# A change to a kernel

A Trainium2 kernel in raw Bass for eight cores. Each change is traced through the code before it is run; then its result is given, and at the end why.

## The inputs

From the reference program:

~~~python
kernel_name = 'mk_prb_d2_jaxref_r8_24f289'
~~~

The reference program's inputs, by name, type and shape, before any split over the cores:

~~~text
L0_attn_x: float32 [16, 512, 128]
L0_attn_Q: float32 [64, 128, 16]
L0_attn_K: float32 [64, 128, 16]
L0_attn_V: float32 [64, 128, 16]
L0_attn_W: float32 [128, 64, 16]
L0_ffn_w_gate: int32 [384, 128]
L0_ffn_w_up: int32 [384, 128]
L0_ffn_w_down: int32 [128, 384]
L1_attn_Wq: float32 [128, 128]
L1_attn_Wv: float32 [128, 128]
L1_attn_Wo: float32 [128, 128]
L1_attn_bo: float32 [128]
L1_ffn_router_w: float32 [8, 128]
L1_ffn_w_gate: float32 [8, 256, 128]
L1_ffn_w_up: float32 [8, 256, 128]
L1_ffn_w_down: float32 [8, 128, 256]
~~~

## The kernel

This version passes the check below. Parts that the changes do not touch are left out, as marked.

~~~python
from contextlib import ExitStack
import numpy as np
import concourse.bass as bass
from concourse import mybir
F32 = mybir.dt.float32
F16 = mybir.dt.float16
BF16 = mybir.dt.bfloat16
I32 = mybir.dt.int32
ALU = mybir.AluOpType
ACT = mybir.ActivationFunctionType
AX_X = mybir.AxisListType.X
P = 128
CORES = 8
ALL_BATCH, SEQ, D = 16, 512, 128
BATCH = ALL_BATCH // CORES
# ... lines 16 to 19 left out
NPAIR = H // 2
UNITS = BATCH * NPAIR
# ... lines 22 to 62 left out
def wait(eng, sem, value):
    if value > 0:
        eng.wait_ge(sem, value)
# ... lines 66 to 124 left out
def program(nc, c):
# ... lines 126 to 129 left out
    with nc.Block() as block:
        @block.sync
        def _(sp):
            w.load_first(sp)
            for u in range(UNITS):
# ... lines 135 to 138 left out
        def _(pe):
# ... lines 140 to 147 left out
            pe.wait_ge(at0.exp_done, 3 * 2 * UNITS)
            ffn.tensor_gate_up(pe, 0, 0)
            w.wait_constants(pe)
            pe.wait_ge(at0.pT_copied, 3 * 2 * UNITS)
# ... lines 152 to 158 left out
            at1.tensor_maxima(pe, 6, at1.AHEAD)
            at1.tensor(pe)
            experts.tensor_gate_up(pe, 0, 0)
            at1.turn_sums(pe, "after", at1.LAST - 1)
            at1.tensor_last_values(pe)
            experts.tensor_gate_up(pe, 0, 1)
            at1.turn_sums(pe, "after", at1.LAST)
            for u in expert_units:
                if u > 0:
                    for k in range(NFH):
                        experts.tensor_gate_up(pe, u, k)
                        if u == 1 and k == 0:
                            at1.turn_mixed(pe, "after")
                    if u == 1:
                        at1.project_out(pe, "after")
                    experts.tensor_down(pe, u - 1)
            experts.tensor_down_last(pe, expert_units[-1])
        @block.scalar
        def _(act):
            w.load_quarter(act, 0)
            w.high_half(act)
            norm0.first_high(act)
            at0.scalar_first(act)
            at0.scalar_units(act)
            at0.copy_values(act, at0.last)
            beside.scalar(act, UNITS - 1, 1)
            at0.scalar_turn_last(act)
            ffn.scalar_tanh(act, 0, 0)
            ffn.scalar_tanh(act, 0, 1)
            ffn.scalar_tanh(act, 0, 2)
            at0.y_high(act, at0.last)
            at1.scalar(act)
            at1.copy_y(act, at1.LAST - 1)
            experts.scalar_silu(act, 0, 0)
            at1.copy_y(act, at1.LAST)
            experts.scalar_silu(act, 0, 1)
            for u in expert_units:
                if u > 0:
                    for k in range(NFH):
                        experts.scalar_silu(act, u, k)
                        if u == 1 and k == 0:
                            at1.scalar_last_out(act)
                for k in range(NFH):
                    experts.scalar_high(act, u, k)
        @block.vector
        def _(dve):
            norm0.statistics(dve, 0, w.x_landed, 16)
            norm0.normalise(dve, 0)
            w.low_half(dve)
            norm0.first_low(dve)
            at0.vector_first(dve)
            at0.vector_units(dve)
            at0.add(dve, at0.last - 1)
            at1.vector_maxima(dve, range(0, 4))
            ffn.vector_multiply(dve, 0, 0)
            at1.vector_maxima(dve, range(4, 6))
            ffn.vector_multiply(dve, 0, 1)
            ffn.vector_multiply(dve, 0, 2)
            at0.y_low(dve, at0.last)
            at1.vector_maxima(dve, range(6, at1.AHEAD))
            at1.vector(dve)
            at1.take_sums(dve, "after", at1.LAST - 1)
            experts.vector_multiply(dve, 0, 0)
            at1.take_sums(dve, "after", at1.LAST)
            experts.vector_multiply(dve, 0, 1)
            for u in expert_units:
                if u > 0:
                    for k in range(NFH):
                        experts.vector_multiply(dve, u, k)
                    if u == expert_units[-1]:
                        for k in range(NFH):
                            experts.low(dve, u, k)
                    if u == 1:
                        at1.add(dve, "after", BATCH - 1)
                    experts.vector_mix(dve, u - 1, at1.spare_emptied, x_added)
            experts.vector_mix(dve, BATCH * E - 1, at1.spare_emptied, x_added)
        @block.gpsimd
        def _(pool):
            w.constants(pool)
            at1.clear(pool)
# ... lines 239 to 245 stand in the diff
                ffn.gpsimd_gate(pool, 0, k)
            for k in range(NHID):
                ffn.gpsimd_high(pool, 0, k)
                ffn.low(pool, 0, k)
            at1.gpsimd(pool)
            for u in expert_units[:-1]:
                for k in range(NFH):
                    experts.low(pool, u, k)
def gpsimd_behind(pool, c, g):
    w, norm0, norm1, beside, at1 = c.weights, c.norm0, c.norm1, c.beside, c.attention1
    if g == 0:
        w.split(pool, 2, 3)
        w.high(pool, 3)
    elif g == 1:
        w.low(pool, 3)
        w.high(pool, 4)
    elif g == 2:
        w.low(pool, 4)
        w.high(pool, 5)
    elif g == 3:
        w.low(pool, 5)
        w.scale_ffn(pool)
    elif g == 4:
        norm0.normalise(pool, 1, range(0, 3))
    elif g == 5:
        norm0.normalise(pool, 1, range(3, NB))
        w.high(pool, 6)
    elif g == 6:
        w.low(pool, 6)
        w.high(pool, 7)
    elif g == 7:
        w.low(pool, 7)
        w.split(pool, 8, 10)
    elif g == 8:
        w.split_piece(pool, 0)
        w.piece_high(pool, 1)
    elif g == 9:
        w.piece_low(pool, 1)
        w.split_piece(pool, 2)
    elif g in (10, 12, 14):
        k = (g - 10) // 2
        beside.raise_gate(pool, k)
        w.piece_high(pool, 3 + k)
    elif g in (11, 13, 15):
        k = (g - 11) // 2
        beside.split_hidden(pool, k)
        w.piece_low(pool, 3 + k)
    elif g == 16:
        w.split_piece(pool, 6)
        w.piece_high(pool, 7)
    elif g == 17:
        w.piece_low(pool, 7)
        w.split_piece(pool, 8)
    elif g == 18:
        w.split_piece(pool, 9)
        w.piece_high(pool, 10)
    elif g == 19:
        w.piece_low(pool, 10)
        w.split_piece(pool, 11)
    elif g == 21:
        norm1.newton(pool, 0)
    elif g == 22:
        norm1.normalise(pool, 0, range(0, 3))
    elif g == 23:
        norm1.normalise(pool, 0, range(3, NB))
    elif g == 24:
        w.wait_constants(pool)
        at1.add_bias(pool, 0, range(0, 2))
    elif g == 25:
        at1.add_bias(pool, 0, range(2, NB))
    elif g == 26:
        pool.wait_ge(at1.cleared, 2)
        pool.wait_ge(beside.queries_taken, 1)
        at1.turn_parts(pool, 0, H, at1.rotating, 0)
    elif g == 27:
        at1.add_parts(pool, 0, H, at1.rotating, 0)
    elif g == 28:
        at1.take_rest(pool, 0, H, at1.rotating, 0, at1.rotated_ready)
    elif g == 29:
        at1.copy_strip(pool, 0, 0, NG - 1)
    elif g == 30:
        at1.copy_strip(pool, 0, NG - 1, 1)
class Weights:
    QUARTER = H // 4 * 2 * DQ
    def __init__(self, nc, c, ctx, layer0):
        def sb(name, shape, dt=F32):
            return layer0.enter_context(nc.sbuf_tensor(f"loaded_{name}", shape, dt))
        def sem(name):
            return ctx.enter_context(nc.semaphore(f"w_{name}"))
# ... lines 335 to 340 left out
        self.x_landed = [sem(f"x_landed{t}") for t in range(NT - NB + 1)]
        self.loaded = {n: sem(f"{n}_loaded") for n in ("qk0", "qk1", "qk2", "qk3", "v", "w", "ffn", "layer1", "moe0", "moe1",
                                                       "moe2", "moe3", "moe_down0", "moe_down1",
                                                       "constants")}
        self.hi_done, self.first_split = sem("hi_done"), sem("first_split")
        self.pool_hi, self.pool_scaled, self.split_done = sem("pool_hi"), sem("pool_scaled"), sem("split_done")
        self.piece_made, self.piece_split = sem("piece_made"), sem("piece_split")
        self.ident_ready = sem("ident_ready")
# ... lines 349 to 466 left out
class Norm:
    NEWTON = 3
    ROOT = 4 + 1
    def __init__(self, nc, c, ctx, name, banks, newton=3):
        def sb(n, shape):
            return ctx.enter_context(nc.sbuf_tensor(f"{name}_{n}", shape, F32))
        def sem(n):
            return ctx.enter_context(nc.semaphore(f"{name}_{n}"))
# ... lines 475 to 481 left out
        self.chain, self.normed_ready, self.turned, self.hi_done, self.lo_done, self.first_turned, self.first_hi = map(
            sem, ("chain", "normed_ready", "turned", "hi_done", "lo_done", "first_turned", "first_hi"))
# ... lines 484 to 538 left out
    def normalise(self, eng, b, tiles=range(NB)):
        c = self.c
        means, _, rstd, _, _ = self.of(b)
        eng.wait_ge(self.chain, self.steps * (b + 1))
        for t in tiles:
            eng.tensor_scalar(self.normed[b][:, t, :], c.x[:, b * NB + t, :], means[:, t:t + 1],
                                   rstd[:, t:t + 1], ALU.subtract, ALU.mult).then_inc(self.normed_ready, 1)
    def halves(self):
        half = SEQ // 2
        return [(slice(n * half, (n + 1) * half), self.half_bank[n][:, 0:half]) for n in range(2)]
    def first_turn(self, pe):
        for t in range(NB):
            n, at = divmod(t, NB // 2)
            pe.wait_ge(self.normed_ready, t + 1)
            mm = pe.transpose(self.half_bank[n][:, at * P:(at + 1) * P], self.normed[0][:, t, :], self.c.ident[:, :])
            if t == NB // 2 - 1:
                mm.then_inc(self.first_turned, 1)
        mm.then_inc(self.turned, 1)
    def first_high(self, act):
        (first, first_bank), (second, second_bank) = self.halves()
        act.wait_ge(self.first_turned, 1)
        act.activation(self.c.xT[0][:, first], first_bank, ACT.Copy).then_inc(self.first_hi, 1)
        act.wait_ge(self.turned, 1)
        act.activation(self.c.xT[0][:, second], second_bank, ACT.Copy).then_inc(self.hi_done, 1)
    def first_low(self, dve):
        (first, first_bank), (second, second_bank) = self.halves()
        dve.wait_ge(self.first_hi, 1)
        dve.tensor_tensor(self.c.xT[1][:, first], first_bank, self.c.xT[0][:, first], ALU.subtract)
        dve.wait_ge(self.hi_done, 1)
        dve.tensor_tensor(self.c.xT[1][:, second], second_bank, self.c.xT[0][:, second], ALU.subtract
                          ).then_inc(self.lo_done, 1)
    def turn(self, pe, b):
        pe.wait_ge(self.normed_ready, NB * (b + 1))
        for t in range(NB):
            mm = pe.transpose(self.bank[b][:, t * P:(t + 1) * P], self.normed[b][:, t, :], self.c.ident[:, :])
        return mm
    def high_half(self, act, b, turned, count):
        act.wait_ge(turned, count)
        act.activation(self.c.xT[0][:, b * SEQ:(b + 1) * SEQ], self.bank[b], ACT.Copy).then_inc(self.hi_done, 1)
    def low_half(self, dve, b, done):
        at = slice(b * SEQ, (b + 1) * SEQ)
        dve.wait_ge(self.hi_done, b + 1)
        dve.tensor_tensor(self.c.xT[1][:, at], self.bank[b], self.c.xT[0][:, at], ALU.subtract).then_inc(done, 1)
class Unit:
    def __init__(self, number):
        self.number, self.batch, self.pair = number, number // NPAIR, number % NPAIR
    def __add__(self, n):
        return Unit(self.number + n)
    def __sub__(self, n):
        return Unit(self.number - n)
def exists(unit):
    return 0 <= unit.number < UNITS
class Attention0:
    SHARE = ((3,), (2, 0), (1,))
    TURNS = (((0, 0),), ((1, 0), (3, 3 * P)), ((2, 0),))
    MOVES = 4
    def __init__(self, nc, c, ctx, memory):
        def sb(n, shape, dt=F32):
            return memory.enter_context(nc.sbuf_tensor(f"at0_{n}", shape, dt))
        def sem(n):
            return ctx.enter_context(nc.semaphore(f"at0_{n}"))
        self.c = c
        self.first, self.last = Unit(0), Unit(UNITS - 1)
        self.halves = [sb(f"halves{j}", [P, 2, SEQ], F16) for j in range(2)]
        self.query = [sb(f"query{j}", [P, SEQ], F16) for j in range(2)]
        self.key = [sb(f"key{j}", [P, 2, SEQ], F16) for j in range(2)]
        self.prob = [[sb(f"prob{j}_{i}", [P, (i + 1) * P]) for i in range(NB)] for j in range(2)]
        self.probT = [[sb(f"probT{j}_{k}", [P, SEQ - k * P]) for k in range(NB)] for j in range(2)]
        self.neg_max, self.total, self.inv_total = (
            [sb(f"{n}{j}", [P, NB]) for j in range(2)] for n in ("neg_max", "total", "inv_total"))
        self.val = sb("val", [P, NB, 2 * DQ])
        self.yT = [sb(f"yT_{n}", [P, SEQ], F16) for n in ("hi", "lo")]
        self.first_bank = [[c.banks(n)[0:DQ, :] for n in pair] for pair in ((0, 6), (7, 5))]
        self.mix_bank = c.banks(1)
        s_bank = [c.banks(2 + n) for n in range(3)]
        self.pT_bank = [c.banks(5 + n) for n in range(3)]
        self.place = {3: s_bank[0][:, 0:4 * P], 2: s_bank[1][:, 0:3 * P], 0: s_bank[1][:, 3 * P:4 * P],
                      1: s_bank[2][:, 0:2 * P]}
        self.qk_ready, self.val_ready, self.s_ready, self.pT_ready, self.y_ready, self.z_ready = map(
            sem, ("qk_ready", "val_ready", "s_ready", "pT_ready", "y_ready", "z_ready"))
        self.hi_done, self.exp_done, self.pT_copied, self.val_copied, self.y_hi_done = map(
            sem, ("hi_done", "exp_done", "pT_copied", "val_copied", "y_hi_done"))
        self.max_done, self.lo_done, self.sums_inverted, self.prob_ready, self.y_lo_done, self.z_added = map(
            sem, ("max_done", "lo_done", "sums_inverted", "prob_ready", "y_lo_done", "z_added"))
        self.first_ready, self.first_hi, self.first_lo = map(sem, ("first_ready", "first_hi", "first_lo"))
        self.moved = [sem(f"moved{j}") for j in range(2)]
    def qk_bank(self, unit, j):
        g = 2 * unit.number + j
        return self.c.banks(1 if g == 2 else 0)
    def xT(self, n, unit, at, size):
        first = unit.batch * SEQ + at
        return self.c.xT[n][:, first:first + size]
    def project_qk(self, pe, unit, j):
        c, head = self.c, 2 * unit.pair + j
        u = unit.number
        g = 2 * u + j
        if unit.pair == 0 and j == 0:
            pe.wait_ge(c.norm0.lo_done, unit.batch + 1)
        if unit.batch == 0 and head % 4 == 0:
            if head == 0:
                pe.wait_ge(c.weights.first_split, 1)
            else:
                c.weights.wait_split(pe, f"qk{head // 4}")
        if u == 0:
            for bank, rows in zip(self.first_bank[j], (slice(0, DQ), slice(DQ, P))):
                for n, (a, b) in enumerate(HALVES):
                    mm = pe.matmul(bank, c.QK[a][:, head, rows], self.xT(b, unit, 0, SEQ), start=n == 0, stop=n == 2)
                mm.then_inc(self.first_ready, 1)
            return
        if g >= 4:
            pe.wait_ge(self.lo_done, g - 2)
        for n, (a, b) in enumerate(HALVES):
            mm = pe.matmul(self.qk_bank(unit, j), c.QK[a][:, head, :], self.xT(b, unit, 0, SEQ),
                           start=n == 0, stop=n == 2)
        mm.then_inc(self.qk_ready, 1)
    def project_values(self, pe, unit):
        c, u = self.c, unit.number
        if u == 0:
            c.weights.wait_split(pe, "v")
            pe.wait_ge(self.lo_done, 1)
        wait(pe, self.y_lo_done, u)
        for t in range(NB):
            for n, (a, b) in enumerate(HALVES):
                mm = pe.matmul(self.mix_bank[:, t * P:(t + 1) * P], self.xT(a, unit, t * P, P),
                               c.VT[b][:, unit.pair * 2 * DQ:(unit.pair + 1) * 2 * DQ], start=n == 0, stop=n == 2)
        mm.then_inc(self.val_ready, 1)
    def scores(self, pe, unit, j):
        u = unit.number
        g = 2 * u + j
        if u == 0:
            pe.wait_ge(self.first_lo, 2 * j + 2)
            (q_hi, q_lo), (k_hi, k_lo) = (self.first_halves(2 * j + n) for n in range(2))
            products = [(q_hi, k_hi), (q_hi, k_lo), (q_lo, k_hi)]
        else:
            pe.wait_ge(self.moved[j], 16 * self.MOVES * u)
            products = [(self.query[j], self.key[j][:, n]) for n in range(2)]
        for k, blocks in enumerate(self.SHARE):
            wait(pe, self.exp_done, 3 * (g - 1) + k + 1)
            for i in blocks:
                for n, (query, key) in enumerate(products):
                    mm = pe.matmul(self.place[i], query[:, i * P:(i + 1) * P], key[:, 0:(i + 1) * P],
                                   start=n == 0, stop=n == len(products) - 1)
            mm.then_inc(self.s_ready, 1)
    def turn(self, pe, unit, j, k):
        g = 2 * unit.number + j
        bank, keys = self.pT_bank[k], self.TURNS[k]
        pe.wait_ge(self.prob_ready, g + 1)
        wait(pe, self.pT_copied, 3 * (g - 1) + k + 1)
        if bank is self.pT_bank[2]:
            self.c.beside.wait_left(pe, (unit.number, j))
        for kb, at in keys:
            for i in range(kb, NB):
                mm = pe.transpose(bank[:, at + (i - kb) * P:at + (i - kb + 1) * P],
                                  self.prob[j][i][:, kb * P:(kb + 1) * P], self.c.ident[:, :])
        mm.then_inc(self.pT_ready, 1)
    def weigh_values(self, pe, unit):
        u = unit.number
        pe.wait_ge(self.pT_copied, 6 * u + 6)
        pe.wait_ge(self.val_copied, u + 1)
        wait(pe, self.z_added, u)
        for kb in range(NB):
            for j in range(2):
                mm = pe.matmul(self.mix_bank[j * DQ:(j + 1) * DQ, kb * P:SEQ], self.val[:, kb, j * DQ:(j + 1) * DQ],
                               self.probT[j][kb][:, :], start=kb == 0, stop=kb == NB - 1)
        mm.then_inc(self.y_ready, 1)
    def project_out(self, pe, unit):
        c, u = self.c, unit.number
        if u == 0:
            c.weights.wait_split(pe, "w")
        pe.wait_ge(self.y_lo_done, u + 1)
        pe.wait_ge(self.val_copied, min(u + 2, UNITS))
        for t in range(NB):
            for n, (a, w) in enumerate(HALVES):
                mm = pe.matmul(self.mix_bank[:, t * P:(t + 1) * P], self.yT[a][:, t * P:(t + 1) * P],
                               c.W[w][:, unit.pair, :], start=n == 0, stop=n == 2)
        mm.then_inc(self.z_ready, 1)
    def tensor_first(self, pe):
        self.project_qk(pe, self.first, 0)
        self.project_qk(pe, self.first, 1)
    def tensor_units(self, pe):
        for u in range(UNITS):
            unit = Unit(u)
            self.scores(pe, unit, 0)
            if u == 0:
                self.project_qk(pe, self.first + 1, 0)
            if exists(unit - 2):
                self.project_out(pe, unit - 2)
            if exists(unit - 1):
                for k in range(len(self.TURNS)):
                    self.turn(pe, unit - 1, 1, k)
            if exists(unit + 1):
                self.project_qk(pe, unit + 1, 1)
            self.scores(pe, unit, 1)
            self.c.beside.tensor(pe, u, 0)
            if exists(unit - 1):
                self.weigh_values(pe, unit - 1)
            else:
                self.project_values(pe, unit)
            for k in range(len(self.TURNS)):
                self.turn(pe, unit, 0, k)
            if exists(unit + 2):
                self.project_qk(pe, unit + 2, 0)
            if exists(unit - 1):
                self.project_values(pe, unit)
            self.c.beside.tensor(pe, u, 1)
    def tensor_turn_last(self, pe):
        for k in range(len(self.TURNS)):
            self.turn(pe, self.last, 1, k)
    def first_halves(self, n):
        j, is_key = divmod(n, 2)
        query, key, halves = self.query[j][0:DQ, :], self.key[j][0:DQ, :, :], self.halves[j][0:DQ, :, :]
        return (key[:, 0], key[:, 1]) if is_key else (query, halves[:, 1])
    def first_high(self, act, n):
        act.wait_ge(self.first_ready, n + 1)
        act.activation(self.first_halves(n)[0], self.first_bank[n // 2][n % 2], ACT.Copy, scale=QK_SCALE
                       ).then_inc(self.first_hi, 1)
    def qk_high(self, act, unit, j):
        u = unit.number
        act.wait_ge(self.qk_ready, 2 * u + j - 1)
        wait(act, self.moved[j], 16 * self.MOVES * (u - 1))
        act.activation(self.halves[j][:, 0, :], self.qk_bank(unit, j), ACT.Copy, scale=QK_SCALE
                       ).then_inc(self.hi_done, 1)
    def exponentials(self, act, unit, j, k):
        g = 2 * unit.number + j
        wait(act, self.pT_ready, 3 * (g - 1))
        act.wait_ge(self.max_done, 3 * g + k + 1)
        for i in self.SHARE[k]:
            op = act.activation(self.prob[j][i][:, :], self.place[i], ACT.Exp, bias=self.neg_max[j][:, i:i + 1],
                                scale=-1.0, accum_out=self.total[j][:, i:i + 1])
        op.then_inc(self.exp_done, 1)
    def copy_turned(self, act, unit, j, k):
        u = unit.number
        bank, keys = self.pT_bank[k], self.TURNS[k]
        wait(act, self.y_ready, u)
        act.wait_ge(self.pT_ready, 3 * (2 * u + j) + k + 1)
        for kb, at in keys:
            op = act.activation(self.probT[j][kb][:, :], bank[:, at:at + SEQ - kb * P], ACT.Copy)
        op.then_inc(self.pT_copied, 1)
    def y_high(self, act, unit):
        u = unit.number
        act.wait_ge(self.y_ready, u + 1)
        wait(act, self.z_ready, u)
        act.activation(self.yT[0][:, :], self.mix_bank, ACT.Copy).then_inc(self.y_hi_done, 1)
    def copy_values(self, act, unit):
        u = unit.number
        act.wait_ge(self.val_ready, u + 1)
        wait(act, self.y_ready, u)
        act.activation(self.val[:, :, :].rearrange("p t d -> p (t d)"), self.mix_bank, ACT.Copy
                       ).then_inc(self.val_copied, 1)
    def scalar_first(self, act):
        for n in range(4):
            self.first_high(act, n)
    def scalar_units(self, act):
        for u in range(UNITS):
            unit = Unit(u)
            if exists(unit - 1):
                self.copy_values(act, unit - 1)
                self.c.beside.scalar(act, u - 1, 1)
            for k in range(len(self.SHARE)):
                self.exponentials(act, unit, 0, k)
                if u == 0 and k == 0:
                    self.qk_high(act, self.first + 1, 0)
            if exists(unit - 1):
                for k in range(len(self.TURNS)):
                    self.copy_turned(act, unit - 1, 1, k)
            if exists(unit + 1):
                self.qk_high(act, unit + 1, 1)
            self.c.beside.scalar(act, u, 0)
            for k in range(len(self.SHARE)):
                self.exponentials(act, unit, 1, k)
            if exists(unit - 1):
                self.y_high(act, unit - 1)
            for k in range(len(self.TURNS)):
                self.copy_turned(act, unit, 0, k)
            if exists(unit + 2):
                self.qk_high(act, unit + 2, 0)
    def scalar_turn_last(self, act):
        for k in range(len(self.TURNS)):
            self.copy_turned(act, self.last, 1, k)
    def first_low(self, dve, n):
        hi, lo = self.first_halves(n)
        dve.wait_ge(self.first_hi, n + 1)
        dve.scalar_tensor_tensor(out=lo, in0=self.first_bank[n // 2][n % 2], scalar=QK_SCALE, in1=hi, op0=ALU.mult,
                                 op1=ALU.subtract).then_inc(self.first_lo, 1)
    def qk_low(self, dve, unit, j):
        dve.wait_ge(self.hi_done, 2 * unit.number + j - 1)
        dve.scalar_tensor_tensor(out=self.halves[j][:, 1, :], in0=self.qk_bank(unit, j), scalar=QK_SCALE,
                                 in1=self.halves[j][:, 0, :], op0=ALU.mult, op1=ALU.subtract
                                 ).then_inc(self.lo_done, 1)
    def maxima(self, dve, unit, j):
        g = 2 * unit.number + j
        if g == 0:
            dve.wait_ge(self.c.weights.ident_ready, 4)
        for k, blocks in enumerate(self.SHARE):
            dve.wait_ge(self.s_ready, 3 * g + k + 1)
            for i in blocks:
                mask = self.c.causal[:, SEQ - (i + 1) * P:SEQ]
                op = dve.tensor_tensor_reduce(out=self.place[i], in0=self.place[i], in1=mask, scale=-1.0, scalar=-MASKED,
                                              op0=ALU.add, op1=ALU.min, accum_out=self.neg_max[j][:, i:i + 1])
            op.then_inc(self.max_done, 1)
    def invert(self, dve, unit, j):
        g = 2 * unit.number + j
        dve.wait_ge(self.exp_done, 3 * (g + 1))
        dve.reciprocal(self.inv_total[j][:, :], self.total[j][:, :]).then_inc(self.sums_inverted, 1)
    def normalise(self, eng, g):
        j = g % 2
        eng.wait_ge(self.sums_inverted, g + 1)
        for i in range(NB):
            prob = self.prob[j][i][:, :]
            op = eng.tensor_scalar(prob, prob, self.inv_total[j][:, i:i + 1], 1.0, ALU.mult, ALU.mult)
        op.then_inc(self.prob_ready, 1)
    def y_low(self, dve, unit):
        dve.wait_ge(self.y_hi_done, unit.number + 1)
        dve.tensor_tensor(self.yT[1][:, :], self.mix_bank, self.yT[0][:, :], ALU.subtract).then_inc(self.y_lo_done, 1)
    def add(self, dve, unit):
        u = unit.number
        dve.wait_ge(self.z_ready, u + 1)
        wait(dve, self.z_added, u)
        x = self.c.x[:, unit.batch * NB:(unit.batch + 1) * NB, :]
        dve.scalar_tensor_tensor(out=x, in0=self.mix_bank.rearrange("p (t d) -> p t d", d=D), scalar=OUT_SCALE,
                                 in1=x, op0=ALU.mult, op1=ALU.add).then_inc(self.z_added, 1)
    def vector_first(self, dve):
        for n in range(4):
            self.first_low(dve, n)
# ... lines 863 to 870 stand in the diff
            self.c.beside.vector(dve, u, 0)
            self.invert(dve, unit, 0)
            if u == 0:
                self.normalise(dve, 0)
            self.c.beside.vector(dve, u, 1)
            self.maxima(dve, unit, 1)
            self.c.beside.vector(dve, u, 2)
            if exists(unit + 1):
# ... lines 879 to 884 stand in the diff
    def move(self, sp, u):
        for j in range(2 if u else 0):
            sp.wait_ge(self.lo_done, 2 * u + j - 1)
            wait(sp, self.s_ready, 3 * (2 * u + j - 1))
            q, k = self.halves[j][0:DQ, :, :], self.halves[j][DQ:P, :, :]
            for n in range(2):
                rows = slice(n * DQ, (n + 1) * DQ)
                sp.dma_start(self.query[j][rows, :], q[:, n, :]).then_inc(self.moved[j], 16)
                sp.dma_start(self.key[j][rows, :, :], k).then_inc(self.moved[j], 16)
class Gated:
    def __init__(self, nc, c, ctx, name, n_experts, weights, down, n_hid, gate, up, out, last_out=(),
                 first_batch=0):
        def sem(n):
            return ctx.enter_context(nc.semaphore(f"{name}_{n}"))
        self.c, self.n_experts, self.weights, self.down, self.n_hid = c, n_experts, weights, down, n_hid
        self.gate, self.up, self.out = ([c.banks(n) for n in banks] for banks in (gate, up, out))
        self.last_out = [c.banks(n) for n in last_out]
        self.first_batch = first_batch
        self.gate_ready, self.up_ready, self.gated_done, self.product_done, self.hi_done, self.lo_done = map(
            sem, ("gate_ready", "up_ready", "gated_done", "product_done", "hi_done", "lo_done"))
        self.out_ready, self.added, self.stored = map(sem, ("out_ready", "added", "stored"))
        self.gate_taken, self.curve_raised = map(sem, ("gate_taken", "curve_raised"))
    def tensor_gate_up(self, pe, u, k):
        c, b, e = self.c, self.first_batch + u // self.n_experts, u % self.n_experts
        x = [c.xT[n][:, b * SEQ:(b + 1) * SEQ] for n in range(2)]
        for m, (bank, ready, emptied) in enumerate(((self.gate[k], self.gate_ready, self.gated_done),
                                                    (self.up[k], self.up_ready, self.product_done))):
            wait(pe, emptied, self.n_hid * (u - 1) + k + 1)
            for n, (w, a) in enumerate(HALVES):
                mm = pe.matmul(bank, self.weights[w][:, e, m, k * P:(k + 1) * P], x[a], start=n == 0, stop=n == 2)
            mm.then_inc(ready, 1)
    def tensor_down(self, pe, u, tiles=range(NB)):
        e, j, out = u % self.n_experts, u % 2, self.out[u % len(self.out)]
        pe.wait_ge(self.lo_done, self.n_hid * (u + 1))
        wait(pe, self.added, u - 1)
        for t in tiles:
            for k in range(self.n_hid):
                for n, (a, w) in enumerate(HALVES):
                    mm = pe.matmul(out[:, t * P:(t + 1) * P], self.c.hidden[j][k][a][:, t * P:(t + 1) * P],
                                   self.down[w][:, e, k, :], start=k == 0 and n == 0,
                                   stop=k == self.n_hid - 1 and n == 2)
        if t == NB - 1:
            mm.then_inc(self.out_ready, 1)
    def tensor_down_last(self, pe, u):
        e, j = u % self.n_experts, u % 2
        wait(pe, self.added, u - 1)
        for k in range(self.n_hid):
            pe.wait_ge(self.lo_done, self.n_hid * u + k + 1)
            for t in range(NB):
                for n, (a, w) in enumerate(HALVES):
                    mm = pe.matmul(self.last_out[t][:, 0:P], self.c.hidden[j][k][a][:, t * P:(t + 1) * P],
                                   self.down[w][:, e, k, :], start=k == 0 and n == 0,
                                   stop=k == self.n_hid - 1 and n == 2)
        mm.then_inc(self.out_ready, 1)
    def scalar_silu(self, act, u, k):
        act.wait_ge(self.gate_ready, self.n_hid * u + k + 1)
        wait(act, self.product_done, self.n_hid * (u - 1) + k + 1)
        act.activation(self.c.act_gate[k][:, :], self.gate[k], ACT.Silu).then_inc(self.gated_done, 1)
    def scalar_tanh(self, act, u, k):
        act.wait_ge(self.gate_ready, self.n_hid * u + k + 1)
        act.activation(self.c.act_gate[k][:, :], self.gate[k], ACT.Tanh, scale=0.5)
        act.activation(self.c.product[k][:, :], self.gate[k], ACT.Copy, scale=0.5).then_inc(self.gate_taken, 1)
    def gpsimd_gate(self, pool, u, k):
        curve, half_gate = self.c.act_gate[k][:, :], self.c.product[k][:, :]
        pool.wait_ge(self.gate_taken, self.n_hid * u + k + 1)
        pool.tensor_scalar(curve, curve, 1.0, 1.0, ALU.add, ALU.mult).then_inc(self.curve_raised, 1)
        pool.wait_ge(self.curve_raised, self.n_hid * u + k + 1)
        pool.tensor_tensor(curve, half_gate, curve, ALU.mult).then_inc(self.gated_done, 1)
    def scalar_high(self, act, u, k):
        act.wait_ge(self.product_done, self.n_hid * u + k + 1)
        wait(act, self.out_ready, u - 1)
        act.activation(self.c.hidden[u % 2][k][0][:, :], self.c.product[k][:, :], ACT.Copy).then_inc(self.hi_done, 1)
    def gpsimd_high(self, pool, u, k):
        pool.wait_ge(self.product_done, self.n_hid * u + k + 1)
        pool.tensor_scalar(self.c.hidden[u % 2][k][0][:, :], self.c.product[k][:, :], 1.0, 1.0, ALU.mult, ALU.mult
                           ).then_inc(self.hi_done, 1)
    def low(self, eng, u, k):
        hi, lo = self.c.hidden[u % 2][k]
        eng.wait_ge(self.hi_done, self.n_hid * u + k + 1)
        eng.tensor_tensor(lo[:, :], self.c.product[k][:, :], hi[:, :], ALU.subtract).then_inc(self.lo_done, 1)
# ... lines 965 to 995 left out
class Beside:
# ... lines 997 to 1002 left out
    def __init__(self, nc, c, ctx):
        def sem(n):
            return ctx.enter_context(nc.semaphore(f"beside_{n}"))
# ... lines 1006 to 1009 left out
        self.gate_ready, self.gate_taken, self.curve_raised, self.gated_ready = map(
            sem, ("gate_ready", "gate_taken", "curve_raised", "gated_ready"))
        self.up_ready, self.product_ready, self.hi_done, self.lo_done, self.out_ready, self.added = map(
            sem, ("up_ready", "product_ready", "hi_done", "lo_done", "out_ready", "added"))
        self.queries_ready, self.queries_taken, self.packed_turned, self.queries_turned = map(
            sem, ("queries_ready", "queries_taken", "packed_turned", "queries_turned"))
# ... lines 1016 to 1120 left out
class Routing:
    PER_CHOICE = 13
    STEPS = 2 * PER_CHOICE + 1
    def __init__(self, nc, c, ctx, bank):
        def sb(n, shape):
            return ctx.enter_context(nc.sbuf_tensor(f"route_{n}", shape, F32))
        def sem(n):
            return ctx.enter_context(nc.semaphore(f"route_{n}"))
# ... lines 1129 to 1132 left out
        self.chain, self.gap_ready, self.gate_ready = map(sem, ("chain", "gap_ready", "gate_ready"))
# ... lines 1134 to 1196 left out
class Attention1:
# ... lines 1198 to 1210 left out
    def __init__(self, nc, c, ctx):
        def sb(n, shape, dt=F32):
            return ctx.enter_context(nc.sbuf_tensor(f"at1_{n}", shape, dt))
        def sem(n):
            return ctx.enter_context(nc.semaphore(f"at1_{n}"))
# ... lines 1216 to 1230 left out
        self.max_scored, self.scored, self.y_ready, self.spare_filled = map(
            sem, ("max_scored", "scored", "y_ready", "spare_filled"))
        self.max_done, self.max_hi_done, self.max_packed, self.y_copied, self.exp_done, self.spare_emptied = map(
            sem, ("max_done", "max_hi_done", "max_packed", "y_copied", "exp_done", "spare_emptied"))
        self.cleared, self.rotating, self.rotated_ready = map(
            sem, ("cleared", "rotating", "rotated_ready"))
        self.strips_copied, self.values_ready, self.inverted, self.bias_added = map(
            sem, ("strips_copied", "values_ready", "inverted", "bias_added"))
# ... lines 1239 to 1419 left out
    def down(self, pe, group, s, t):
        if (group, s) == self.DOWN:
            pe.wait_ge(self.c.attention0.z_added, UNITS)
# ... lines 1423 to 1540 left out
    def vector(self, dve):
        for group in range(GROUPS):
            b, g = divmod(group, NG)
            for s in range(GH):
# ... lines 1545 to 1549 left out
                if (group, s) == self.NORM:
                    self.c.ffn0.vector_add(dve, 0, self.c.attention0.z_added, UNITS)
# ... lines 1552 to 1614 left out
    def gpsimd(self, pool):
        c = self.c
        c.norm1.newton(pool, 1)
        c.norm1.normalise(pool, 1)
# ... lines 1619 to 1656 left out
~~~

## The check

Each version is built for the chip and then run in the instruction-level simulator with its race detector on. The run must end, and the outputs must be finite and agree with the reference within bounds. A version can fail by a data race, a semaphore race, a deadlock, NaN or inf, wrong values, a read of memory that it has not written, or a refusal by the build. The simulator fills memory that was never written with NaN and refuses most reads of bytes that still belong to an earlier tile.

## Change 1, to the kernel above

~~~diff
--- before.py
+++ after.py
@@ -239,7 +239,7 @@
             pool.wait_ge(norm0.lo_done, 1)
             w.split(pool, 0, 2)
             for g in range(2 * UNITS):
-                if g > 0:
+                if 0 < g < 2 * UNITS - 1:
                     at0.normalise(pool, g)
                 gpsimd_behind(pool, c, g)
             for k in range(NHID):
@@ -863,8 +863,10 @@
     def vector_units(self, dve):
         for u in range(UNITS):
             unit = Unit(u)
+            if u > 0 and exists(unit + 1):
+                self.qk_low(dve, unit + 1, 0)
             self.maxima(dve, unit, 0)
-            if exists(unit + 1):
+            if u == 0:
                 self.qk_low(dve, unit + 1, 0)
             if exists(unit - 2):
                 self.add(dve, unit - 2)
@@ -879,6 +881,8 @@
                 self.qk_low(dve, unit + 1, 1)
             self.c.beside.vector(dve, u, 3)
             self.invert(dve, unit, 1)
+            if unit.number == UNITS - 1:
+                self.normalise(dve, 2 * UNITS - 1)
             if exists(unit - 1):
                 self.y_low(dve, unit - 1)
             self.c.beside.vector(dve, u, 4)
~~~

### Trace

1. The diff, hunk by hunk.
 - `program`, gpsimd block: the guard becomes `0 < g < 2 * UNITS - 1`, so Pool drops `at0.normalise` for the last g. Touches `prob[1]`, `inv_total[1]`, `sums_inverted`, `prob_ready`.
 - `vector_units`, top: for u > 0, `qk_low(unit + 1, 0)` moves ahead of `maxima(unit, 0)`; for u = 0 it stays behind. Touches `halves[0]`, qk bank 0, `hi_done`, `lo_done`.
 - `vector_units`, tail: at u = UNITS - 1, Vector runs `normalise(dve, 2 * UNITS - 1)` after `invert(unit, 1)`.

2. Sizes. The definition of H is left out. Branches of `gpsimd_behind` reach g = 30, which fits UNITS = 16 and g = 0..31; the argument below holds for any UNITS. With 16, Vector now does g = 0 and 31, Pool does 1..30, and each g is normalised once.

3. Hoisted `qk_low`: can it wait for something behind it on Vector? At u = 1 it is qk_low(2,0) and waits `hi_done` 3. That is ACT's `qk_high(unit + 2, 0)` at the end of ACT loop 0. It needs `qk_ready` 3, from PE `project_qk(unit + 2, 0)` in loop 0, which waits `lo_done` 2. The two earlier ones are qk_low(1,0) and qk_low(1,1), both in Vector loop 0. `moved[0]` 64 needs `lo_done` 1 and `s_ready` 3. Nothing there needs maxima(1,0).

4. Middle trip, u = 7: qk_low(8,0) waits `hi_done` 15, from ACT loop 6. ACT ahead of it needs `max_done` for g = 13, `y_ready` 6 and `pT_ready` for g = 12. PE `weigh_values` of unit 5 in loop 6 waits `z_added` 5, given by add(4) in Vector loop 6. PE project_qk(8,0) waits `lo_done` 14, whose last increment is qk_low(7,1), in Vector loop 6. All are ahead of loop 7. The `beside` bodies are left out, but their calls keep their place in each loop. At u = 14 it is qk_low(15,0), `hi_done` 29, the same pattern; at u = 15 neither branch runs. No cycle in the printed lines.

5. Does the hoist disturb memory or counts? `lo_done` is still incremented by Vector alone in the order (1,0), (1,1), (2,0). The overwrite of `halves[0][:, 1]` follows `hi_done`, and qk_high had waited for `moved[0]`, so the earlier DMA read is over. Bank 0 is next written by project_qk(u+1,1), which waits `lo_done` 2u+1, precisely this qk_low. Closed.

6. New Vector normalise, operands: `prob[1][i]` fp32 SBUF in place, with pointer scalar `inv_total[1]`, is the same form as g = 0 on Vector. Is the reciprocal visible? The Trainium skill's Vector page says the DRAIN does not make a same-engine read-after-write safe; `eng.wait_ge(self.sums_inverted, g + 1)` waits 32, reached by the reciprocal's own increment. `exp_done` 96, waited in invert, covers the probabilities. The data side closes.

7. `prob_ready` now: g = 0 from Vector, 1..30 from Pool, 31 from Vector. First handover: Pool normalise(1) waits `sums_inverted` 2, which Vector increments in invert(0,1), behind normalise(0) on its in-order queue. That increment is ordered.

8. Last handover: must Pool's 31st increment (g = 30) precede Vector's for g = 31? Vector's normalise(31) waits only `sums_inverted` 32, its own semaphore. Behind it, `exp_done` 96 needs ACT exponentials(15,1), which wait `pT_ready` 3*(31-1) = 90 and `max_done`. `pT_ready` 90 covers turns of g = 0..29, hence `prob_ready` 30 only. `s_ready` 96 comes from PE scores(15,1), issued after turn(14,1) and before turn(15,0); its `exp_done` waits reach 93. None needs `prob_ready` 31.

9. The other side: Pool normalise(30) waits `sums_inverted` 31, then runs after `gpsimd_behind` of g = 29, a strip copy with waits left out. Nothing shown holds Vector for it.

10. Consumer: PE turn(15,0) does `pe.wait_ge(self.prob_ready, g + 1)` = 31. With 30 counted, either Pool's g = 30 increment or Vector's g = 31 increment can meet it. If Vector's does, PE transposes `prob[0]` while Pool may still be scaling it. Previously all of 1..31 came from Pool, in its order. Only the omitted `beside.vector(dve, 15, 1..3)` could add an edge, and no printed line shows one.

11. Is Pool left without an edge on g = 31? Its next work, `gpsimd_gate`, waits `gate_taken`, given after the gate matmuls that PE issues behind `exp_done` 96; no further fault is shown.

12. Weighing: the hoist closes. The moved normalise gives `prob_ready` two unordered producers around value 31. The data race on `prob[0]` is a possible consequence on some schedules; the ambiguous wait exists on every schedule. Forecast: a semaphore race at the wait for 31.

Verdict before the run: it fails with a semaphore race (chance of passing: 9 in 100).

### Result

The version failed with a semaphore race.

~~~text
SemaphoreRace: DVE (I-5820) increments semaphore 178:at0_prob_ready from 31 to 32 and is not ordered after PE (I-2053)'s wait for it >= 31, which can be met by Pool (I-6852) (incremented it to 31) and also by this update: on hardware the wait may pass after either.
~~~

## Trying a fix

Step 10 found it: PE's wait for `prob_ready` >= 31 belongs to turn(15,0), Pool (I-6852) is normalise(30), DVE (I-5820) is normalise(31). Vector's increment must follow Pool's, so Vector needs a wait for 31 before it; the moved work stays.

~~~diff
--- before.py
+++ after.py
@@ -883,4 +883,5 @@
             self.invert(dve, unit, 1)
             if unit.number == UNITS - 1:
+                dve.wait_ge(self.prob_ready, 2 * UNITS - 1)
                 self.normalise(dve, 2 * UNITS - 1)
             if exists(unit - 1):
~~~

Vector's increment to 32 now follows all 31 increments that PE's wait counts. Pool's normalise(30) needs `sums_inverted` 31, given earlier on Vector. The new risk is a deadlock if left-out Pool work up to g = 29 needs `beside.vector(dve, 15, 4)` behind the wait; that is unlikely, since its printed waits belong to earlier work. A memory race hidden by the first report is the other risk. Chance of passing: 88 in 100.

The patched version passed the check.

The run confirms that the added wait closes the race and brings no deadlock in the simulator; the patched version was not run on a chip. It is a cure and keeps both moves. It gives up overlap: `y_low` for unit 14 and `beside.vector(dve, 15, 4)` now stand behind Pool's g = 30. By the printed code, wait and normalise could instead follow that `y_low`; this was not run. The forecast's "unlikely" guessed at left-out Pool work.

## Why change 1 failed

The deciding rule comes from how a wait for at least a count works: an increment that it did not count is safe when ordered after the wait, or after the increments that it counted. Before the change, the increments for g = 1 to 31 stood on Pool's own queue.

By the printed code a chip could be harmed: with Pool late, PE transposes `prob[0]` while it is not yet fully scaled. That outcome was not run.

The trace in hindsight. The forecast was right, and steps 8 to 10 decided it. Two statements do not hold as written. Step 8 calls g = 30 "Pool's 31st increment", but it is the 31st on `prob_ready` and Pool's 30th, since g = 0 is Vector's. Step 10 says that only `beside.vector(dve, 15, 1..3)` could add an edge, but `beside.scalar(act, u, 0)` at u = 15, which ACT runs ahead of `exponentials(15,1)`, and `beside.wait_left`, which PE calls in turn(14,1) ahead of scores(15,1), are also left out and stand in the chain. Neither changes the forecast. Step 2 inferred UNITS = 16 from the branches; the message's 31 to 32 confirms it. Steps 4 and 10 rested on the omitted `beside` bodies, and step 9 on an omitted strip copy. The message settles that no edge from them orders the pair. The patched version keeps the hoisted `qk_low`, and its pass supports steps 3 to 5 in the simulator. The `prob[0]` race named in step 10 was not reported separately; the repair closes its route too.

To carry over. When one iteration of a counted producer moves to another engine, check at each handover whether the new engine's increment is ordered after the old engine's last one, or after the wait that counts that last one. If it is ordered after neither, the wait for the old engine's last count can pass early. A wait for that last count on the new engine, ahead of its own increment, restores the order; check first that nothing the old engine still needs stands behind that wait.
